# A change to a kernel

A Trainium2 kernel in raw Bass. Each change is traced through the code before it is run; then its result is given, and at the end why.

## The inputs

The reference program's inputs, by name, type and shape:

~~~text
x: float32 [16, 256, 256]
ctx_1024: float32 [16, 256, 256]
fside_Bx16xSxS2_0: float32 [16, 16, 256, 256]
L0_xattn_wq: float32 [256, 1024]
L0_xattn_bq: float32 [1024]
L0_xattn_wk: float32 [256, 1024]
L0_xattn_bk: float32 [1024]
L0_xattn_wv: float32 [256, 1024]
L0_xattn_bv: float32 [1024]
L0_xattn_wo: float32 [1024, 256]
L0_xattn_bo: float32 [256]
L0_xattn_ln_g: float32 [256]
L0_xattn_ln_b: float32 [256]
L1_xattn_Wq1: float32 [16, 256, 16]
L1_xattn_Wk1: float32 [16, 256, 16]
L1_xattn_Wv1: float32 [16, 256, 16]
L1_xattn_Wq2: float32 [16, 256, 16]
L1_xattn_Wk2: float32 [16, 256, 16]
L1_xattn_Wv2: float32 [16, 256, 16]
L1_xattn_ln1_g: float32 [256]
L1_xattn_ln1_b: float32 [256]
L1_xattn_ln2_g: float32 [256]
L1_xattn_ln2_b: float32 [256]
L1_xattn_ln3_g: float32 [256]
L1_xattn_ln3_b: float32 [256]
L1_xattn_fc1_w: float32 [256, 256]
L1_xattn_fc1_b: float32 [256]
L1_xattn_fc2_w: float32 [256, 256]
L1_xattn_fc2_b: float32 [256]
~~~

## The kernel

This version passes the check below. Parts that the changes do not touch are left out, as marked.

~~~python
import itertools
from contextlib import ExitStack
import numpy as np
import concourse.bass as bass
from concourse import mybir
P = 128
F32 = mybir.dt.float32
F32R = mybir.dt.float32r
BF16 = mybir.dt.bfloat16
I32 = mybir.dt.int32
ALU = mybir.AluOpType
ACT = mybir.ActivationFunctionType
AX = mybir.AxisListType
BIG = 1.0e30
LN_EPS0 = 1e-6
LN_EPS1 = 1e-5
NPT = 4
# ... lines 18 to 30 stand in the diff
""".split()
def step_name(s):
    part, rest = s.split(".")
    kind = rest.rstrip("0123456789")
    return part, (kind if part in "ab" else f"{part}.{kind}"), rest[len(kind):]
HEAD = """
x.ld x.in w.c0 x.qk0 w.c1 x.qk1 x.sc0 x.ex0 x.rc0 x.sc1 x.v0 w.c2 w.c3 x.v1 x.tn0 x.v2 x.qk2 x.ex1 w.ld x.v3
x.qk3 w.bo x.rc1 x.sc2 x.ex2 x.rc2 x.qk4 x.tn1 x.wg0 x.sc3 x.wg1 x.tn2 x.ex3 x.rc3 w.s0 x.ld:1 w.rs x.wg2 w.s1
x.sc4 x.qk5 w.s2 x.tn3 x.ex4 x.rc4 x.sc5 x.qk6 x.ex5 x.rc5 x.tn4 x.sc6 x.qk7 x.tn5 w.s3 x.wg3 x.sc7 x.ex6
x.in:1 x.pr0 x.ex7 x.rc6 w.s4 x.rc7 x.wg4 w.s5 x.wg5 x.ld:2 x.qk0:1 x.tn6 w.s6 x.qk1:1 x.wg6 w.s7 x.tn7
# ... lines 41 to 81 stand in the diff
        "T": "", "cT": ("c0", "c1"), "q": "", "k": "", "first": "", "v": "", "len": "", "mT": "01", "Bw": "0123",
        "z": ("z0", "z1"), "f.T": "", "f.h": "", "f.o": ("o0", "o1")}
SCORES = {"x.sc": "01234567", "A": "01234567"}
PAIRS = {"x.tn": "01234567", "Bt": "01234567"}
SLOTS = {**SCORES, **PAIRS}
NSLOT = 4
NORMS = {"x.ln": "", "z": "", "f.o": ""}
CASTS = {"x.in": ("xT", "cT"), "T": "", "cT": ("c0", "c1"), "f.T": ""}
LAYERS = ("q", "k", "first", "v", "z", "cT", "ld")
def uses_of(s, kinds):
    part, name, number = step_name(s)
    if name not in kinds:
        return []
    if isinstance(kinds[name], tuple):
        return [f"{part}.{use}" for use in kinds[name]]
    return [s] if number in kinds[name] else []
class Plan:
    def __init__(self, batches):
        def pairs(tokens):
            return [(t.split(":")[0], int((t.split(":") + ["0"])[1])) for t in tokens]
        lagged = pairs(SCHEDULE)
        self.batches = batches
        lags = [lag for _, lag in lagged]
        first, last = pairs(HEAD), [(s, batches - 1 - left) for s, left in pairs(TAIL)]
        listed = {*first, *last}
        self.order = first + [(s, i - lag) for i in range(min(lags), batches + max(lags)) for s, lag in lagged
                              if 0 <= i - lag < batches and (s, i - lag) not in listed] + last
        self.at = {step: k for k, step in enumerate(self.order)}
        steps = {(s, j) for s, _ in lagged for j in range(batches)} | {(s, j) for s, j in pairs(HEAD) if s[0] == "w"}
        assert set(self.order) == steps and len(self.order) == len(steps)
        self.work, self.scores, self.pairs, self.norms, self.casts = map(
            self.places, (WORK, SCORES, PAIRS, NORMS, CASTS))
        self.bank, self.nth, self.before = {}, {}, {}
# ... lines 115 to 132 left out
        self.contexts = [("x.cT" if s == "x.ld" else "b.c1", j) for s, j in self.order if s in ("x.ld", "b.ld")]
        self.ends = [[k for k in self.pairs if k[0][2:] == f"Bt{4 * g + 3}"] for g in range(2)]
        self.weighed = [k for k in self.work if k[0][2:] == "Bw3"]
# ... lines 136 to 140 left out
    def check(self):
        at, all_ = self.at, range(self.batches)
        def ordered(*steps):
            places = [at[s] for s in steps if 0 <= s[1] < self.batches]
            assert places == sorted(places), steps
# ... lines 146 to 150 left out
        for j in all_:
            ordered(("x.ld", j - 1), ("x.ld", j), ("x.in", j), ("x.v0", j), ("x.v1", j), ("x.v2", j), ("x.v3", j), ("x.wg0", j))
            ordered(("a.n", j - NX), ("x.ld", j))
        ordered(("w.c0", 0), ("x.qk0", 0))
        ordered(("w.c1", 0), ("x.v0", 0))
        ordered(("w.c2", 0), ("x.qk4", 0))
        ordered(*((f"w.c{k}", 0) for k in range(4)), ("w.ld", 0), *((f"w.s{k}", 0) for k in range(8)), ("w.in", 0), ("a.T", 0))
        ordered(("w.c3", 0), ("w.bo", 0), ("w.rs", 0), ("x.pr0", 0))
        for j in range(self.batches):
            ordered(("x.tn0", j), ("x.qk4", j), ("x.tn2", j))
            ordered(("x.sc0", j), ("x.v0", j))
            ordered(("b.z", j), ("b.n", j), ("f.st", j), ("b.z", j + 1))
            ordered(("x.sc7", j), ("x.in", j + 1))
            ordered(("x.wg3", j), ("x.pr0", j), ("x.wg4", j))
            ordered(("x.pr1", j), ("x.wg0", j + 1))
            ordered(("x.wg7", j), ("x.v0", j + 1))
            ordered(("x.in", j), *((f"x.qk{p}", j) for p in range(8)), ("x.in", j + 1))
            for s in ("sc", "ex", "rc", "tn"):
                ordered(*((f"x.{s}{p}", j) for p in range(8)), (f"x.{s}0", j + 1))
            ordered(*((f"x.wg{p}", j) for p in range(8)), ("x.pr1", j), ("x.ln", j), ("x.n", j), ("a.T", j))
            for p in range(8):
                ordered(*((f"x.{s}{p}", j) for s in ("qk", "sc", "ex", "rc", "tn", "wg")))
                ordered((f"x.rc{p}", j), (f"x.sc{(p + 2) % 8}", j + (p + 2) // 8))
                k = (p + 2) % 8, j + (p + 2) // 8
                ordered((f"x.sc{p}", j), (f"x.qk{k[0]}", k[1]))
                ordered((f"x.tn{p}", j), (f"x.sc{k[0]}", k[1]))
            ordered(("a.z", j), ("x.ln", j + 1))
            ordered(("a.n", j), ("b.T", j), ("b.z", j))
            ordered(("b.z", j), ("a.z", j + 2))
            ordered(("b.z", j), ("b.n", j), ("f.T", j), ("f.h", j), ("f.o", j), ("f.n", j), ("b.z", j + 1))
            ordered(("f.n", j), ("f.st", j), ("f.h", j + 1))
            ordered(("b.ld", j), ("b.T", j), ("b.cT", j), ("b.ld", j + 1))
        for (s, j), (o, i) in itertools.pairwise(self.contexts):
            assert at["x.in" if s[0] == "x" else "b.cT", j] < at["x.ld" if o[0] == "x" else "b.ld", i], (s, j)
        for a, b in ((s, t) for s in "abf" for t in "abf" if s != t):
            for j in all_:
                ends = {"a": ["a.q", "a.k", "a.v"], "b": ["b.q"], "f": ["f.h"]}[a]
                for i in all_:
                    if at[f"{a}.T", j] < at[f"{b}.T", i]:
                        assert all(at[e, j] < at[f"{b}.T", i] for e in ends), (a, b, j, i)
        for j in all_:
            for i in all_:
                if at["b.cT", j] < at["f.h", i]:
                    assert max(at["b.k", j], at["b.v", j]) < at["f.h", i], (j, i)
                else:
                    assert at["f.o", i] < at["b.cT", j], (j, i)
        ends = {"x.ln": "x.n", "a.z": "a.n", "b.z": "b.n", "f.o": "f.n"}
        rows = list(self.norms)
        for (s, j), (t, i) in zip(rows, rows[NN:]):
            assert at[ends[s], j] < at[t, i], (s, j, t, i)
        layers = sorted(((m, j) for m in "ab" for j in all_), key=lambda k: at[f"{k[0]}.q", k[1]])
        for (m, j), (o, i) in itertools.pairwise(layers + [layers[-1]][:0]):
            def then(s, t):
                assert at[f"{m}.{s}", j] < at[f"{o}.{t}", i], (m, j, s, t)
            for s, t in (("q", "q"), ("k", "k"), ("first", "q"), ("first", "k"), ("len", "first"), ("v", "len"), ("Bw3", "v"),
                         ("z", "Bw0"), ("z", "z"), ("n", "z"), ("A7", "A0")):
# ... lines 207 to 213 stand in the diff
            for s in (("q", "qs0", "qs1"), ("first", "ks0", "ks1"), ("k", "ks0")):
                ordered(*((f"{m}.{t}", j) for t in s))
            for s in ("A", "Bt", "sm")[:2 + (m == "a")]:
                ordered(*((f"{m}.{s}{p}", j) for p in range(8)))
            if m == "a":
                for p in range(8):
# ... lines 220 to 226 stand in the diff
    B, S, D = x.shape
    H = fside.shape[1]
    DK0 = 64
    DK1 = D // H
    C = D // P
    NP = H // 2
    E0 = H * DK0
    SPLIT = 3 * DK1
    HP = P // 2
    assert S == 2 * P and C == 2 and H == 16 and DK1 == 16
    plan = Plan(B)
    work, scores, pairs, norms, casts = plan.work, plan.scores, plan.pairs, plan.norms, plan.casts
    stack = ExitStack()
    with stack:
        def sb(name, shape, dt=F32):
            return stack.enter_context(nc.sbuf_tensor(name, shape, dt))
        def sem(name):
            return stack.enter_context(nc.semaphore(name))
        W0 = {n: [sb(f"w0{n}_{p}", [P, C, E0], F32R) for p in ("hi", "lo")] for n in "qkv"}
        Wo = [sb(f"w0o_{p}", [P, E0 // P, D], F32R) for p in ("hi", "lo")]
        W1 = {n: [sb(f"w1{n}_{p}", [P, C, D], F32R) for p in ("hi", "lo")] for n in w1}
        bv_col = sb("bv_col", [P, E0 // P])
        bv_parts = [sb(f"bv_{p}", [P, E0 // P], F32R) for p in ("hi", "lo")]
        rows = sb("rows", [P, len(vec1), D])
        row = {n: rows[:, k, :] for k, n in enumerate(vec1)}
        bq_col = sb("bq_col", [P, NP])
        bk_col = sb("bk_col", [P, NP])
        fb_col = sb("fb_col", [P, C])
        ident = sb("ident", [P, P])
# ... lines 256 to 259 left out
        sel_one = sb("sel_one", [P, NP])
        sel = sb("sel", [P, NP])
# ... lines 262 to 278 left out
        ctx_T = [sb(f"ctx_T_{p}", [P, NP // 2, S], F32R) for p in ("hi", "lo")]
# ... lines 280 to 288 left out
        QS1 = sb("QS1", [P, NP, S], F32R)
        KS1 = sb("KS1", [P, NP, S], F32R)
# ... lines 291 to 295 left out
        rows1 = sb("rows1", [P, 2, S], F32R)
        drop = rows1[32:32 + NP]
        max_row = [rows1[0:NP, g, :] for g in range(2)]
# ... lines 299 to 305 left out
        st = sb("st", [P, 2, 6])
# ... lines 307 to 329 left out
        work_free = [sem(f"work_free{n}") for n in range(2 * NSLOT)]
        a_full = [sem(f"a_full{n}") for n in range(2)]
        a_free = [sem(f"a_free{n}") for n in range(2)]
        cast_done = sem("cast_done")
        shifted = sem("shifted")
        weights_exp = sem("weights_exp")
        rec0_ready = sem("rec0_ready")
        ctx_hi = sem("ctx_hi")
        sc_full = sem("sc_full")
        exp_done = sem("exp_done")
        causal_done = sem("causal_done")
        stats_ready = sem("stats_ready")
        veps_ready = sem("veps_ready")
        rstd_ready = sem("rstd_ready")
        x_norm = sem("x_norm")
        a_norm = sem("a_norm")
        b_norm = sem("b_norm")
        f_norm = sem("f_norm")
        cm_ready = sem("cm_ready")
        q0_ready = sem("q0_ready")
        q0blk_ready = sem("q0blk_ready")
        sel_ready = sem("sel_ready")
        qhi_ready = sem("qhi_ready")
        khi_ready = sem("khi_ready")
        k1_ready = sem("k1_ready")
        drop_ready = sem("drop_ready")
        q_stored = sem("q_stored")
        k_stored = sem("k_stored")
        drop_stored = sem("drop_stored")
        drop_in = [sem(f"drop_in{g}") for g in range(2)]
# ... lines 360 to 373 stand in the diff
        loaded = slice(64 - SPLIT, 64 + SPLIT)
        drop_at = (64 - SPLIT - 2, 64 + SPLIT)
        max_at = (64 - SPLIT - 1, 64 + SPLIT + 1)
        SCALE0 = 0.5 / float(DK0) ** 0.5
        SCALE1 = 1.0 / float(DK1) ** 0.5
        def wait_at_least(eng, signal, value):
            if value > 0:
                eng.wait_ge(signal, value)
        def wait_read(eng, *uses):
            last = {}
            for use in uses:
                last[plan.bank[use]] = max(plan.nth[use] + 1, last.get(plan.bank[use], 0))
            for n, count in last.items():
                eng.wait_ge(work_free[n], count)
        def wait_released(eng, use):
            holders = plan.before[use]
            wait_read(eng, *(last for last in holders if last in work))
            for last in holders:
                if last in pairs:
                    eng.wait_ge(exp_done, pairs[last] + 1)
                elif last in scores:
                    for a in range(2):
                        eng.wait_ge(a_free[a], scores[last] + 1)
        def work_of(use):
            return SCa[plan.bank[use] // 2][:, plan.bank[use] % 2]
        def wait_work_free(eng, use):
            wait_released(eng, use)
            return work_of(use)
        def wait_work_full(eng, use):
# ... lines 403 to 413 left out
        def layer(kind, m, j):
            return plan.layers[kind][f"{m}.{kind}", j]
# ... lines 416 to 420 left out
        halves = [slice(0, E0 // 2), slice(E0 // 2, E0)]
# ... lines 422 to 435 left out
        def _(sp):
            def load_vector(dst, src, loaded):
                sp.dma_start(dst, src, allow_slow_non_contiguous=True).then_inc(loaded, 16)
            def load_weight(n):
                sp.dma_start(staged[n], weight_list[n][0]).then_inc(weights_in[n], 16)
            def load_column(col, m, loaded):
                load_vector(col[:, :], vec0[m].rearrange("(j r) -> r j", r=P), loaded)
            def bias(p, j):
                sp.dma_start(ring[:, p % NR], fside[j, 2 * p:2 * p + 2].rearrange("a (h q) k -> q a h k", q=P))\
                    .then_inc(bias_in[p % NR], 16)
            def load_context(use, j):
                n = plan.contexts.index(use)
                if n > 0:
                    wait_work_full(sp, plan.contexts[n - 1])
                sp.dma_start(c_nat[:, :, :], ctx_in[j].rearrange("(h p) d -> p h d", p=P)).then_inc(c_in, 16)
            def load(j):
                wait_at_least(sp, a_norm, j - NX + 1)
                sp.dma_start(x_nat[:, j % NX], x[j].rearrange("(h p) d -> p h d", p=P)).then_inc(x_in, 16)
                load_context(("x.cT", j), j)
            def turn_x(j, p):
                if (p + NR) // NP + j < B:
                    sp.wait_ge(sc_full, pairs[f"x.tn{p}", j] + 1)
                    bias((p + NR) % NP, j + (p + NR) // NP)
            def load_keep(m, j):
                load_context(("b.c1", j), j)
            def store_part(which, part, slots, n, stored):
                for c in slots:
                    sp.dma_start(scratch[n % 2, which, :, c * DK1:(c + 1) * DK1].rearrange("g d j t -> (d j) g t"),
                                 qk_parts[:, which, part]).then_inc(stored, 16)
            def queries(m, j):
                n = layer("q", m, j)
                for g in range(2):
                    wait_at_least(sp, stacks_in[g], 16 * STACK_LOADS * (n - 1))
                sp.wait_ge(qhi_ready, n + 1)
                store_part(0, 0, (0, 2), n, q_stored)
                wait_read(sp, (f"{m}.q", j))
                store_part(0, 1, (1,), n, q_stored)
            def keys(m, j):
                n = layer("k", m, j)
                sp.wait_ge(khi_ready, n + 1)
                store_part(1, 0, (0, 1), n, k_stored)
                wait_read(sp, (f"{m}.k", j))
                store_part(1, 1, (2,), n, k_stored)
            def drops(m, j):
                n = layer("first", m, j)
                sp.wait_ge(drop_ready, n + 1)
                sp.dma_start(drop_scratch[n % 2].rearrange("g j t -> j g t"), drop[:, :].bitcast(F32)).then_inc(drop_stored, 16)
            def stack_queries(m, j, g):
                n, half = layer("q", m, j), slice(4 * g, 4 * g + 4)
                if n > 0:
                    sp.wait_ge(sc_full, pairs[plan.ends[g][n - 1]] + 1)
                sp.wait_ge(q_stored, 48 * n + 48)
                sp.dma_start(QS1[loaded, half].bitcast(F32), stacked[n % 2, 0, :, half]).then_inc(stacks_in[g], 16)
                sp.dma_start(QS1[max_at[0]:max_at[0] + 1, half].bitcast(F32), KS1[0:1, half].bitcast(F32))\
                    .then_inc(stacks_in[g], 16)
            def stack_keys(m, j, g):
                n, half = layer("first", m, j), slice(4 * g, 4 * g + 4)
                sp.wait_ge(k_stored, 48 * n + 48)
                sp.dma_start(KS1[loaded, half].bitcast(F32), stacked[n % 2, 1, :, half]).then_inc(stacks_in[g], 16)
                sp.wait_ge(drop_stored, 16 * n + 16)
# ... lines 496 to 510 stand in the diff
            def first_weights(j):
                load_weight(0)
                load_weight(1)
                load_column(bq_col, "bq", qk_bias_in)
                load_column(bk_col, "bk", qk_bias_in)
                load_weight(2)
                bias(0, 0)
                load_weight(3)
                bias(1, 0)
                for n in range(4, 8):
                    load_weight(n)
                load_column(bv_col, "bv", vectors_in)
                load_column(fb_col, "fb", vectors_in)
                load_vector(row["bo"], vec1["bo"].partition_broadcast(P), vectors_in)
                for m in vec1:
                    if m != "bo":
                        load_vector(row[m], vec1[m].partition_broadcast(P), rows_in)
            def small_weights(j):
                sp.wait_ge(stacks_cleared, 1)
                sp.dma_start(KS1[max_at[0]:max_at[0] + 1].bitcast(F32), QS1[0:1].bitcast(F32)).then_inc(max_ones_in, 16)
                sp.wait_ge(max_ones_in, 16)
            def load_small_weights(j):
                sp.wait_ge(split_ready, len(weight_list))
                for (dram, _), dst in zip(weight_list1, staged1):
# ... lines 535 to 541 stand in the diff
            g = nc.gpsimd
            n = [0]
            def step(ins):
                n[0] += 1
                ins.then_inc(pool_step, 1)
                pool.wait_ge(pool_step, n[0])
            step(g.memset(ones[:, :], 1.0))
            step(g.memset(ident[:, :], 0.0))
            step(g.affine_select(out=ident[:, :], in_=ident[:, :], compare_op=ALU.not_equal, fill=1.0,
                                 base=0, pattern=[[-1, P]], channel_multiplier=1))
            step(g.memset(mask_q[:, :], -BIG))
            step(g.memset(pick[:, :], 0.0))
            for r in (slice(0, HP), slice(HP, P)):
                step(g.affine_select(out=mask_q[r], in_=mask_q[r], compare_op=ALU.is_gt, fill=0.0,
                                     base=0, pattern=[[1, P]], channel_multiplier=-1))
                step(g.affine_select(out=pick[r], in_=pick[r], compare_op=ALU.not_equal, fill=1.0,
                                     base=HP, pattern=[[-1, P + HP]], channel_multiplier=1))
            step(g.iota(numbers[:, 0], [[1, S]], base=0, channel_multiplier=0))
            step(g.tensor_copy(key_row[:, :], numbers[:, 0]))
            step(g.iota(numbers[:, 0, 0:2], [[P, 2]], base=0, channel_multiplier=1))
            step(g.tensor_copy(key_col[:, :], numbers[:, 0, 0:2]))
            g.memset(neg_half[:, :], -0.5).then_inc(consts_ready, 1)
            pool.wait_ge(consts_ready, 1)
            step(g.memset(QS1[:, :, :].bitcast(F32), 1.0))
            step(g.memset(KS1[0:64].bitcast(F32), 0.0))
            g.memset(KS1[64:P].bitcast(F32), 1.0).then_inc(stacks_cleared, 1)
            pool.wait_ge(stacks_cleared, 1)
            def scale_bias(j, n):
                if n > 0:
                    return
# ... lines 572 to 583 left out
            def normalise(j, p):
                pool.wait_ge(rec0_ready, NP * j + p + 1)
# ... lines 586 to 603 left out
            def first_query(m, j):
                pool.wait_ge(q0_ready, layer("q", m, j) + 1)
# ... lines 606 to 608 left out
            run({"w.c": scale_bias, "w.rs": first_residual, "x.in": lambda j: residual(j) if j > 0 else None, "x.rc": normalise, "sm": causal, "q": first_query,
                 "x.ln": lambda j: power("x.ln", j, LN_EPS0), "z": lambda m, j: power(f"{m}.z", j, LN_EPS1),
                 "f.o": lambda j: power("f.o", j, LN_EPS1)})
        @block.scalar
        def _(act):
# ... lines 614 to 625 left out
            def cast_inputs(j):
                cast(T1x, ("x.xT", j))
                cast(T2x, ("x.cT", j))
# ... lines 629 to 657 left out
            def exps(pair, scale):
                n = pairs[pair]
                act.wait_ge(sc_full, n + 1)
                cols = slice(0, S + P if pair[0][0] == "a" else 2 * S)
                s.activation(PTa[:, n % NPT, :, cols], slot_of(pair)[:, :, cols], ACT.Exp, scale=scale)\
                    .then_inc(exp_done, 1)
            def query_part(m, j):
                n = layer("q", m, j)
# ... lines 666 to 669 left out
            def keys(m, j):
                n = layer("k", m, j)
# ... lines 672 to 683 left out
            run({"x.in": cast_inputs, "x.ex": weights_x, "x.wg": context_x, "T": lambda m, j: cast(T1, (f"{m}.T", j)), "cT": cast_masked, "f.T": lambda j: cast(T1, ("f.T", j)),
# ... lines 685 to 688 left out
        def _(dve):
# ... lines 690 to 707 left out
            def centre(use, src, gain):
                for h in range(2):
                    mark(v.bn_stats(st[:, h], src[:, h]))
# ... lines 711 to 714 left out
                v.bn_aggr(mv[:, k, 0], st[:, 0])
                v.bn_aggr(mv[:, k, 1], st[:, 1]).then_inc(stats_ready, 1)
# ... lines 717 to 727 left out
            def transposed_inputs(j):
                split(T1x, ("x.xT", j))
                split(T2x, ("x.cT", j))
            def score(j, p):
                slot = p % NR
                w = slot_of((f"x.sc{p}", j))
                dve.wait_ge(bias_in[slot], 16 * (NP // NR) * j + 16 * (p // NR) + 16)
# ... lines 735 to 742 left out
            def reciprocals(j, p):
                dve.wait_ge(weights_exp, NP * j + p + 1)
                v.reciprocal(rec0[:, p % NR], sums[:, p % NR]).then_inc(rec0_ready, 1)
            def context_rest(j, p):
                use = f"x.wg{p}", j
                w = wait_work_full(dve, use)
                dve.wait_ge(ctx_hi, NP * j + p + 1)
# ... lines 750 to 757 left out
            def norm_x(j):
                centre(("x.ln", j), x_nat[:, j % NX], "ln_g")
            def scale_x(j):
                scale(("x.ln", j), x_nat[:, j % NX], x_nat[:, j % NX], "ln_b", x_norm)
# ... lines 762 to 779 left out
            def query_part(m, j):
                use = f"{m}.q", j
                n = layer("q", m, j)
# ... lines 783 to 787 left out
            def key_part(m, j):
                use = f"{m}.k", j
                n = layer("k", m, j)
# ... lines 791 to 793 left out
            def lengths(m, j):
                use = f"{m}.first", j
                n = layer("first", m, j)
# ... lines 797 to 805 left out
                for gr in range(2):
                    ins = v.tensor_scalar(sel_len[:, NP * gr:NP * (gr + 1)], sel[:, :], length[:, gr:gr + 1], 1.0,
# ... lines 808 to 810 left out
                for gr in range(2):
                    ins = v.tensor_scalar(drop[:, gr], key_row[32:32 + NP, :], length[32:32 + NP, gr:gr + 1], -BIG,
# ... lines 813 to 817 left out
                for kh in range(2):
                    ins = v.tensor_scalar(keep[:, kh], w[:, 0:H], key_col[:, kh:kh + 1], None, ALU.is_gt)
                freed(ins, use)
            def values(m, j):
                wait_read(dve, (f"{m}.len", j))
                n = layer("v", m, j)
                use = f"{m}.v", j
                w = wait_work_full(dve, use)
                if n > 0:
                    wait_work_full(dve, plan.weighed[n - 1])
                freed(v.tensor_tensor(V1[:, :, :, 0:DK1],
                                      w[:, :].rearrange("p (k h d) -> p k h d", k=2, d=DK1),
                                      keep[:, :, :].unsqueeze(3).broadcast_to([P, 2, H, DK1]), ALU.mult), use)
                v.tensor_copy(V1[:, :, :, DK1:], keep[:, :, :].unsqueeze(3).broadcast_to([P, 2, H, DK1]))\
                    .then_inc(v1_ready, 1)
            def maxima(m, j, p):
                n = scores[f"{m}.A{p}", j] + 1
                w = slot_of((f"{m}.A{p}", j))
                blocks, width = (3, P) if m == "a" else (2, S)
                for gr in range(2):
                    dve.wait_ge(a_full[gr], n)
                    v.tensor_reduce(out=neg_max[:, 0:blocks, 8 * (p // 4) + 4 * gr + p % 4], in_=w[:, gr, 0:blocks * width]
                                    .rearrange("p (h t) -> p h t", h=blocks), axis=AX.X, op=ALU.max, negate=True)\
                        .then_inc(a_free[gr], 1)
                if m == "a" and p % 4 == 3:
                    for gr in range(2):
                        dve.wait_ge(a_free[gr], n)
                    half = slice(8 * (p // 4), 8 * (p // 4) + 8)
                    v.tensor_tensor(neg_max[:, 1, half], neg_max[:, 1, half], neg_max[:, 2, half], ALU.min)\
                        .then_inc(max_ready, 1)
# ... lines 848 to 854 stand in the diff
                                  else (xa[:, j % 2], mask1[:, j % 2], xb))
                if m == "b":
                    wait_at_least(dve, out_stored, 16 * j)
                for h in range(2):
                    use = f"{m}.z{h}", j
                    w = wait_work_full(dve, use)
                    zz = w[:, :].rearrange("p (u g e) -> p g u e", g=2, e=32)
                    rr = rec1[:, :].rearrange("p (g u) -> p g u", g=2)
                    step(v.reciprocal(rr, zz[:, :, :, DK1]))
                    freed(v.tensor_tensor(tmp[:, h].rearrange("p (g u d) -> p g u d", g=2, d=DK1),
                                          zz[:, :, :, 0:DK1],
                                          rr.unsqueeze(3).broadcast_to([P, 2, NP, DK1]), ALU.mult), use)
                    wait_read(dve, use)
                    mark(v.scalar_tensor_tensor(dst[:, h], tmp[:, h], mask[:, h:h + 1], src[:, h],
                                                ALU.mult, ALU.add))
                wait_steps()
                centre((f"{m}.z", j), dst, ("ln1_g", "ln2_g")["ab".index(m)])
            def scale_attention(m, j):
                if m == "a":
                    scale(("a.z", j), xa[:, j % 2], xa[:, j % 2], "ln1_b", a_norm)
                    dve.wait_ge(a_norm, j + 1)
                else:
                    scale(("b.z", j), xb, xb, "ln2_b", b_norm)
                    dve.wait_ge(b_norm, j + 1)
            def hidden(j):
                use = "f.h", j
                w = wait_work_full(dve, use)[:, :].rearrange("p (c t) -> p c t", c=C)
                for c in range(C):
                    mark(v.tensor_scalar(tmp[:, c], w[:, c], fb_col[:, c:c + 1], 0.0, ALU.add, ALU.max))
                wait_steps()
# ... lines 885 to 908 left out
            def output_bias(j):
                dve.wait_ge(consts_ready, 1)
                v.tensor_reduce(out=sel_one[:, :], in_=ident[:, :].rearrange("p (e j) -> p j e", j=NP), axis=AX.X,
# ... lines 912 to 915 left out
                v.tensor_copy(blk[:, :].rearrange("p (e j) -> p e j", j=NP),
                              sel_one[:, :].unsqueeze(1).broadcast_to([P, DK1, NP])).then_inc(sel_step, 1)
# ... lines 918 to 932 left out
            def small_weights(j):
                dve.wait_ge(split_ready, len(weight_list) + len(weight_list1))
            run({"x.in": transposed_inputs, "x.sc": score, "x.rc": reciprocals, "x.wg": context_rest,
                 "x.pr": add_projection,
                 "x.ln": norm_x, "x.n": scale_x, "T": transposed, "cT": masked_context, "q": query_part,
                 "first": lengths, "k": key_part, "len": kept, "v": values, "A": maxima, "mT": transposed_maxima,
                 "z": attention, "n": scale_attention, "f.T": lambda j: split(T1, ("f.T", j)), "f.h": hidden,
                 "f.o": norm_output, "f.n": scale_output, "w.c": lower_parts, "w.bo": output_bias,
                 "w.s": small_weight, "w.in": small_weights})
        @block.tensor
        def _(pe):
# ... lines 944 to 952 left out
            every = slice(None)
# ... lines 954 to 960 left out
            def transposed_inputs(j):
                pe.wait_ge(x_in, 16 * j + 16)
                transpose4(("x.xT", j), x_nat[:, j % NX])
                pe.wait_ge(c_in, 16 * plan.contexts.index(("x.cT", j)) + 16)
                transpose4(("x.cT", j), c_nat)
            def values_x(j, u):
# ... lines 967 to 970 left out
                wait_read(pe, ("x.cT", j))
                kh, half = u // 2, u % 2
                filled(product(w[:, :], [(cut(T2x, every, c, slice(kh * P, (kh + 1) * P)),
                                          cut(W0["v"], every, c, slice(512 * half, 512 * half + 512)))
                                         for c in range(C)]), use)
            def queries_keys_x(j, p):
# ... lines 977 to 980 left out
                if p == 0:
                    wait_read(pe, ("x.xT", j), ("x.cT", j))
                col = slice(p * P, (p + 1) * P)
# ... lines 984 to 987 left out
            def score(j, p):
                wait_read(pe, (f"x.qk{p}", j))
                w = wait_slot_free(pe, (f"x.sc{p}", j))
                for qh in range(2):
                    for a in range(2):
                        r = slice(DK0 * a, DK0 * a + DK0)
# ... lines 994 to 1006 left out
            def weigh_x(j, p):
# ... lines 1008 to 1013 left out
                for kh in range(2):
                    for a in range(2):
                        r = slice(DK0 * a, DK0 * a + DK0)
# ... lines 1017 to 1019 left out
            def project(j, v_):
# ... lines 1021 to 1023 left out
                for h in range(2):
                    ins = product(w[:, h * D:(h + 1) * D],
                                  [(cut(ctx_T, every, p % 4, slice(h * P, (h + 1) * P)), cut(Wo, every, p, every))
# ... lines 1027 to 1045 left out
            def grouped(use, weight, T, *T_uses):
                w = wait_work_free(pe, use)
                wait_read(pe, *T_uses)
                for gr in range(2):
                    ins = product(w[:, gr * S:(gr + 1) * S],
                                  [(cut(weight, every, c, slice(gr * P, (gr + 1) * P)), cut(T, every, c, every))
# ... lines 1052 to 1060 left out
            def first_scores(m, j):
                use = f"{m}.first", j
                pe.wait_ge(q0blk_ready, layer("q", m, j) + 1)
                pe.wait_ge(k1_ready, layer("k", m, j) + 1)
# ... lines 1065 to 1068 left out
            def lengths(m, j):
                use = f"{m}.len", j
                pe.wait_ge(sel_ready, layer("first", m, j) + 1)
                w = wait_work_free(pe, use)
                filled(t.matmul(w[:, 0:H], ones[:, :], sel_len[:, :], start=True, stop=True), use)
            def values(m, j):
                use = f"{m}.v", j
                w = wait_work_free(pe, use)
                T, T_uses, weight = ((T1, [("a.T", j)], W1["v1"]) if m == "a"
                                     else (T2, [("b.c0", j), ("b.c1", j)], W1["v2"]))
                wait_read(pe, *T_uses)
                for kh in range(2):
                    ins = product(w[:, kh * D:(kh + 1) * D],
                                  [(cut(T, every, c, slice(kh * P, (kh + 1) * P)), cut(weight, every, c, every))
                                   for c in range(C)])
                filled(ins, use)
            def rows_of(gr, with_maximum):
                return slice(0, 64) if gr == 0 else slice(64, max_at[1] + with_maximum)
            def score_maxima(m, j, p):
                if p % 4 == 0:
                    n = layer("first", m, j) + 1
                    pe.wait_ge(stacks_in[p // 4], 16 * STACK_LOADS * n)
                    pe.wait_ge(drop_in[p // 4], 32 * n)
                w = wait_slot_free(pe, (f"{m}.A{p}", j))
                for qh in range(2):
                    q = slice(qh * P, (qh + 1) * P)
# ... lines 1095 to 1104 left out
                    if m == "a":
                        for e in range(2):
                            for gr in range(2):
                                r = slice(HP * gr, HP * gr + HP)
# ... lines 1109 to 1113 left out
            def transposed_maxima(m, j, g):
                use = f"{m}.mT{g}", j
                n = scores[f"{m}.A{4 * g + 3}", j] + 1
# ... lines 1117 to 1122 left out
                for qh in range(2):
                    ins = t.transpose(w[0:NP, qh * P:(qh + 1) * P], neg_max[:, qh, 8 * g:8 * g + 8], ident[:, :])
                filled(ins, use)
            def turn(m, j, p):
                scores_t = wait_slot_free(pe, (f"{m}.Bt{p}", j))
                if p % 4 == 0:
                    pe.wait_ge(max_in[p // 4], 32 * (layer("first", m, j) + 1))
# ... lines 1130 to 1136 left out
            def weigh(m, j, u):
                use = f"{m}.Bw{u}", j
                n = [pairs[f"{m}.Bt{p}", j] for p in (2 * u, 2 * u + 1)]
                if u == 0:
                    pe.wait_ge(v1_ready, layer("v", m, j) + 1)
                if m == "a":
                    pe.wait_ge(causal_done, NP * j + 2 * u + 2)
# ... lines 1144 to 1146 left out
                for kh in range(2):
                    lo = P if m == "a" and kh == 1 else 0
                    for c in range(4):
                        r, gr = 32 * c, c % 2
                        ins = t.matmul(w[r:r + 32, lo:S], V1[:, kh, NP * gr + 2 * u + c // 2, :],
# ... lines 1152 to 1154 left out
            def outputs(m, j):
                for h in range(2):
                    use = f"{m}.z{h}", j
                    w = wait_work_free(pe, use)
                    if h == 0:
                        wait_read(pe, *((f"{m}.Bw{u}", j) for u in range(NP // 2)))
# ... lines 1161 to 1166 left out
            def hidden(j):
# ... lines 1168 to 1170 left out
                for c2 in range(C):
                    ins = product(w[:, c2 * S:(c2 + 1) * S],
                                  [(cut(W1["f1"], every, c, slice(c2 * P, (c2 + 1) * P)), cut(T1, every, c, every))
                                   for c in range(C)])
                filled(ins, use)
            def ffn_output(j):
                wait_read(pe, ("f.h", j))
                for h in range(2):
                    use = f"f.o{h}", j
                    w = wait_work_free(pe, use)
                    filled(product(w[:, 0:D],
                                   [(cut(T2, every, c, slice(h * P, (h + 1) * P)), cut(W1["f2"], every, c, every))
# ... lines 1183 to 1194 left out
            run({"x.in": transposed_inputs, "x.v": values_x, "x.qk": queries_keys_x, "x.sc": score,
                 "x.tn": turn_x, "x.wg": weigh_x, "x.pr": project,
                 "T": transposed, "cT": transposed_masked, "q": queries, "k": keys, "first": first_scores,
                 "v": values, "len": lengths, "A": score_maxima, "mT": transposed_maxima, "Bt": turn, "Bw": weigh,
                 "z": outputs, "f.T": transposed_stream, "f.h": hidden, "f.o": ffn_output, "w.bo": output_bias})
def kernel(x, ctx_1024, fside_Bx16xSxS2_0, **v):
# ... lines 1201 to 1213 left out
    for layer in "12":
        for n in "qk":
            arrays[f"w1{n}{layer}"] = groups_as_columns(a1[f"W{n}{layer}"])
        arrays[f"w1v{layer}"] = heads_as_columns(a1[f"Wv{layer}"])
# ... lines 1218 to 1227 left out
    dram = {n: nc.dram_tensor("in_" + n, a.shape, mybir.dt.from_np(a.dtype), kind="ExternalInput").ap()
# ... lines 1229 to 1231 left out
    out = nc.dram_tensor("out", x.shape, F32, kind="ExternalOutput").ap()
# ... lines 1233 to 1235 left out
~~~

## The check

Each version is built for the chip and then run in the instruction-level simulator with its race detector on. The run must end, and the outputs must be finite and agree with the reference within bounds. A version can fail by a data race, a semaphore race, a deadlock, NaN or inf, wrong values, a read of memory that it has not written, or a refusal by the build. The simulator fills memory that was never written with NaN and refuses most reads of bytes that still belong to an earlier tile.

## Change 1, to the kernel above

~~~diff
--- before.py
+++ after.py
@@ -18,13 +18,13 @@
 NN = 4
 NX = 3
 SCHEDULE = """
-x.ex4 a.A4:1 f.h:3 x.tn3 a.mT0:1 a.A5:1 a.mx0:1 x.rc4 x.wg1 x.wg2 b.T:2 x.qk6 f.o:3 a.Bt0:1 a.Bt1:1 a.sm0:1
+x.ex4 a.A4:1 f.h:3 x.tn3 a.mT0:1 a.A5:1 x.rc4 x.wg1 x.wg2 b.T:2 x.qk6 f.o:3 a.Bt0:1 a.Bt1:1 a.sm0:1
 x.sc5 x.tn4 x.wg3 b.cT:2 a.sm1:1 b.q:2 x.ex5 a.A6:1 a.A7:1 x.rc5 a.Bt2:1 b.k:2 x.qk7 a.Bw0:1 a.mT1:1 a.Bt3:1
-x.sc6 x.ld:-1 a.sm2:1 a.mx1:1 b.qs0:2 b.first:2 a.sm3:1 x.tn5 x.pr0 x.ex6 a.Bw1:1 f.n:3 x.wg4 b.ks0:2 a.Bt4:1
+x.sc6 x.ld:-1 a.sm2:1 b.qs0:2 b.first:2 a.sm3:1 x.tn5 x.pr0 x.ex6 a.Bw1:1 f.n:3 x.wg4 b.ks0:2 a.Bt4:1
 a.Bt5:1 x.sc7 x.in:-1 a.Bt6:1 x.wg5 a.sm4:1 a.Bt7:1 a.sm5:1 b.len:2 x.rc6 x.ex7 b.A0:2 b.A1:2 x.qk0:-1 b.qs1:2
-a.Bw2:1 a.sm6:1 b.ks1:2 x.rc7 b.A2:2 b.ld:1 x.tn6 b.A3:2 b.A4:2 a.sm7:1 x.qk1:-1 x.tn7 b.mT0:2 b.A5:2 b.mx0:2
+a.Bw2:1 a.sm6:1 b.ks1:2 x.rc7 b.A2:2 b.ld:1 x.tn6 b.A3:2 b.A4:2 a.sm7:1 x.qk1:-1 x.tn7 b.mT0:2 b.A5:2
 b.A6:2 x.wg6 a.Bw3:1 b.A7:2 x.sc0:-1 x.ex0:-1 x.sc1:-1 b.v:2 x.wg7 b.Bt0:2 b.Bt1:2 b.mT1:2 x.rc0:-1 a.z:1
-b.mx1:2 x.ex1:-1 x.pr1 x.qk2:-1 b.Bt2:2 b.Bt3:2 x.ln b.Bw0:2 x.rc1:-1 b.Bt4:2 x.qk3:-1 b.Bt5:2 b.Bw1:2 x.n
+x.ex1:-1 x.pr1 x.qk2:-1 b.Bt2:2 b.Bt3:2 x.ln b.Bw0:2 x.rc1:-1 b.Bt4:2 x.qk3:-1 b.Bt5:2 b.Bw1:2 x.n
 f.st:3 x.v0:-1 a.T b.Bt6:2 b.Bt7:2 b.Bw2:2 x.tn0:-1 x.tn1:-1 a.q a.k a.qs0 a.n:1 x.v1:-1 a.first b.Bw3:2
 x.sc2:-1 a.ks0 x.ex2:-1 x.sc3:-1 a.len x.qk4:-1 x.rc2:-1 b.z:2 x.ex3:-1 x.v2:-1 a.qs1 x.qk5:-1 b.n:2 x.tn2:-1
 a.v a.A0 a.ks1 a.A1 x.rc3:-1 x.v3:-1 a.A2 f.T:2 a.A3 x.sc4:-1 x.wg0:-1
@@ -41,41 +41,41 @@
 x.sc0:1 x.wg7 x.sc1:1 x.ex0:1 x.rc0:1 x.pr1 x.ex1:1 x.ln x.qk2:1 x.tn0:1 w.in x.rc1:1 x.qk3:1 x.n a.T x.sc2:1
 x.tn1:1 a.q a.k x.sc3:1 x.v0:1 a.first x.ex2:1 x.qk4:1 x.ex3:1 x.rc2:1 x.v1:1 x.rc3:1 a.qs0 a.ks0 x.tn2:1
 x.v2:1 a.len a.qs1 x.v3:1 x.tn3:1 a.A0 x.sc4:1 a.A1 x.wg0:1 a.A2 a.A3 a.ks1 x.ex4:1 a.v x.wg1:1 x.qk5:1
-x.rc4:1 x.wg2:1 a.mT0 x.sc5:1 x.ex5:1 a.A4 x.wg3:1 x.qk6:1 a.mx0 a.Bt0 a.Bt1 a.A5 a.sm0 a.sm1 x.qk7:1 x.tn4:1
-a.Bw0 x.rc5:1 a.A6 a.Bt2 a.sm2 a.A7 x.sc6:1 x.tn5:1 a.Bt3 a.sm3 a.mT1 x.ex6:1 a.mx1 x.rc6:1 x.pr0:1 x.wg4:1
+x.rc4:1 x.wg2:1 a.mT0 x.sc5:1 x.ex5:1 a.A4 x.wg3:1 x.qk6:1 a.Bt0 a.Bt1 a.A5 a.sm0 a.sm1 x.qk7:1 x.tn4:1
+a.Bw0 x.rc5:1 a.A6 a.Bt2 a.sm2 a.A7 x.sc6:1 x.tn5:1 a.Bt3 a.sm3 a.mT1 x.ex6:1 x.rc6:1 x.pr0:1 x.wg4:1
 a.Bt4 x.sc7:1 x.in:2 a.sm4 a.Bw1 x.ex7:1 x.wg5:1 a.Bt5 x.rc7:1 x.qk0:2 a.Bt6 x.tn6:1 a.sm5 x.qk1:2 a.sm6
 x.sc0:2 a.Bw2 a.Bt7 x.tn7:1 x.ex0:2 x.sc1:2 a.sm7 x.qk2:2 x.wg6:1 b.ld x.wg7:1 a.Bw3 x.rc0:2 a.z x.pr1:1
 x.ex1:2 x.qk3:2 x.ln:1 x.rc1:2 x.n:1 x.tn0:2 x.v0:2 x.v1:2 a.T:1 x.tn1:2 x.sc2:2 a.q:1 x.sc3:2 x.ex2:2 a.k:1
 x.qk4:2 x.ex3:2 a.qs0:1 x.rc2:2 a.first:1 x.v2:2 a.n x.qk5:2 x.rc3:2 x.v3:2 a.len:1 a.ks0:1 a.qs1:1 a.ks1:1
-a.v:1 b.T x.wg0:2 x.tn2:2 a.A0:1 a.A1:1 a.A2:1 a.A3:1 x.sc4:2 x.tn3:2 x.wg1:2 a.mT0:1 a.mx0:1 a.A4:1 a.A5:1
+a.v:1 b.T x.wg0:2 x.tn2:2 a.A0:1 a.A1:1 a.A2:1 a.A3:1 x.sc4:2 x.tn3:2 x.wg1:2 a.mT0:1 a.A4:1 a.A5:1
 x.ex4:2 x.rc4:2 x.sc5:2 x.qk6:2 x.wg2:2 a.Bt0:1 a.sm0:1 a.Bt1:1
 """.split()
 TAIL = """
 x.ex3:1 b.z:4 a.qs1:2 x.rc2:1 x.rc3:1 x.qk4:1 x.qk5:1 a.v:2 a.ks1:2 x.v2:1 a.A0:2 a.A1:2 x.v3:1 x.tn2:1 b.n:4
 a.A2:2 a.A3:2 a.A4:2 x.wg0:1 f.T:4 x.tn3:1 x.sc4:1 x.ex4:1 a.mT0:2 f.h:4 x.qk6:1 x.sc5:1 x.rc4:1 x.wg1:1
-a.mx0:2 a.Bt0:2 b.T:3 x.wg2:1 a.sm0:2 a.Bt1:2 x.ex5:1 f.o:4 b.q:3 b.cT:3 a.A5:2 x.tn4:1 x.wg3:1 a.Bt2:2
+a.Bt0:2 b.T:3 x.wg2:1 a.sm0:2 a.Bt1:2 x.ex5:1 f.o:4 b.q:3 b.cT:3 a.A5:2 x.tn4:1 x.wg3:1 a.Bt2:2
 x.rc5:1 x.ld a.sm1:2 b.k:3 x.qk7:1 x.sc6:1 a.A6:2 a.Bw0:2 a.A7:2 a.sm2:2 x.tn5:1 a.Bt3:2 b.qs0:3 a.mT1:2
-a.sm3:2 a.mx1:2 x.sc7:1 x.ex6:1 x.in x.ex7:1 x.rc6:1 b.first:3 x.pr0:1 x.wg4:1 a.Bw1:2 a.Bt4:2 a.Bt5:2 x.wg5:1
+a.sm3:2 x.sc7:1 x.ex6:1 x.in x.ex7:1 x.rc6:1 b.first:3 x.pr0:1 x.wg4:1 a.Bw1:2 a.Bt4:2 a.Bt5:2 x.wg5:1
 x.qk0 a.sm4:2 b.ks0:3 a.sm5:2 a.Bt6:2 b.A0:3 b.A1:3 x.qk1 x.tn6:1 x.rc7:1 a.Bw2:2 a.Bt7:2 a.sm6:2 b.qs1:3
-b.A2:3 x.wg6:1 b.A3:3 b.ks1:3 a.sm7:2 a.Bw3:2 x.sc0 b.mT0:3 x.tn7:1 a.z:2 b.len:3 b.mx0:3 x.wg7:1 x.ex0 b.A4:3
+b.A2:3 x.wg6:1 b.A3:3 b.ks1:3 a.sm7:2 a.Bw3:2 x.sc0 b.mT0:3 x.tn7:1 a.z:2 b.len:3 x.wg7:1 x.ex0 b.A4:3
 x.v0 f.n:4 x.sc1 x.qk2 b.A5:3 b.Bt0:3 x.rc0 x.pr1:1 x.ln:1 x.ex1 b.Bt1:3 b.v:3 x.n:1 x.rc1 x.v1 b.A6:3 b.A7:3
-b.Bw0:3 x.tn0 a.T:1 x.v2 x.tn1 b.mT1:3 a.n:2 a.q:1 b.mx1:3 b.Bt2:3 a.k:1 b.Bt3:3 x.sc2 x.v3 a.first:1 x.ex2
+b.Bw0:3 x.tn0 a.T:1 x.v2 x.tn1 b.mT1:3 a.n:2 a.q:1 b.Bt2:3 a.k:1 b.Bt3:3 x.sc2 x.v3 a.first:1 x.ex2
 x.qk3 a.qs0:1 a.ks0:1 x.rc2 x.wg0 x.wg1 b.Bt4:3 b.Bw1:3 b.Bt5:3 x.qk4 x.sc3 b.Bt6:3 b.Bt7:3 a.len:1 a.qs1:1
 a.ks1:1 b.Bw2:3 f.st:4 a.A0:1 a.A1:1 a.A2:1 x.ex3 b.Bw3:3 a.A3:1 x.rc3 a.v:1 x.tn2 b.z:3 x.tn3 a.mT0:1 x.sc4
-b.n:3 x.qk5 x.ex4 a.mx0:1 x.qk6 a.A4:1 a.A5:1 f.T:3 x.rc4 x.wg2 a.Bt0:1 x.sc5 a.A6:1 x.ex5 b.ld:2 f.h:3
-a.sm0:1 a.Bt1:1 a.sm1:1 x.rc5 x.wg3 a.A7:1 a.Bt2:1 b.T:2 a.Bw0:1 a.mT1:1 a.Bt3:1 a.mx1:1 x.tn4 a.sm2:1 x.tn5
+b.n:3 x.qk5 x.ex4 x.qk6 a.A4:1 a.A5:1 f.T:3 x.rc4 x.wg2 a.Bt0:1 x.sc5 a.A6:1 x.ex5 b.ld:2 f.h:3
+a.sm0:1 a.Bt1:1 a.sm1:1 x.rc5 x.wg3 a.A7:1 a.Bt2:1 b.T:2 a.Bw0:1 a.mT1:1 a.Bt3:1 x.tn4 a.sm2:1 x.tn5
 f.o:3 b.cT:2 x.sc6 b.q:2 x.qk7 b.k:2 a.sm3:1 x.pr0 b.qs0:2 f.n:3 x.ex6 b.first:2 a.Bw1:1 a.Bt4:1 x.rc6 a.Bt5:1
 x.wg4 a.sm4:1 x.sc7 a.sm5:1 a.Bt6:1 x.wg5 a.Bt7:1 a.Bw2:1 b.ks0:2 b.qs1:2 b.ks1:2 x.ex7 a.sm6:1 b.A0:2 b.A1:2
-b.A2:2 x.rc7 x.tn6 b.A3:2 b.A4:2 b.A5:2 x.wg6 b.mT0:2 x.tn7 b.mx0:2 b.A6:2 x.wg7 a.sm7:1 b.A7:2 b.len:2 f.st:3
-a.Bw3:1 a.z:1 b.Bt0:2 x.pr1 x.ln b.v:2 b.Bt1:2 b.Bt2:2 x.n b.Bt3:2 b.mT1:2 a.T b.Bw0:2 b.mx1:2 a.q a.k b.Bw1:2
+b.A2:2 x.rc7 x.tn6 b.A3:2 b.A4:2 b.A5:2 x.wg6 b.mT0:2 x.tn7 b.A6:2 x.wg7 a.sm7:1 b.A7:2 b.len:2 f.st:3
+a.Bw3:1 a.z:1 b.Bt0:2 x.pr1 x.ln b.v:2 b.Bt1:2 b.Bt2:2 x.n b.Bt3:2 b.mT1:2 a.T b.Bw0:2 a.q a.k b.Bw1:2
 b.Bt4:2 b.Bt5:2 a.first b.Bt6:2 a.qs0 b.Bt7:2 a.ks0 a.n:1 a.len b.Bw2:2 b.Bw3:2 b.z:2 a.A0 b.n:2 a.A1 a.v
-f.T:2 a.A2 a.A3 b.ld:1 f.h:2 a.qs1 a.ks1 a.mT0 b.T:1 a.mx0 a.A4 f.o:2 a.Bt0 a.Bt1 a.Bt2 b.cT:1 a.A5 b.q:1 a.A6
-a.A7 a.sm0 b.k:1 a.sm1 a.Bt3 a.mT1 a.mx1 a.sm2 b.qs0:1 b.first:1 a.Bw0 a.Bt4 b.len:1 a.sm3 a.Bw1 a.sm4 b.ks0:1
+f.T:2 a.A2 a.A3 b.ld:1 f.h:2 a.qs1 a.ks1 a.mT0 b.T:1 a.A4 f.o:2 a.Bt0 a.Bt1 a.Bt2 b.cT:1 a.A5 b.q:1 a.A6
+a.A7 a.sm0 b.k:1 a.sm1 a.Bt3 a.mT1 a.sm2 b.qs0:1 b.first:1 a.Bw0 a.Bt4 b.len:1 a.sm3 a.Bw1 a.sm4 b.ks0:1
 f.n:2 a.Bt5 b.ld a.sm5 a.Bt6 a.Bt7 b.qs1:1 b.A0:1 b.A1:1 b.A2:1 a.sm6 b.A3:1 b.ks1:1 a.Bw2 b.A4:1 a.sm7
-b.mT0:1 b.A5:1 b.A6:1 b.mx0:1 b.A7:1 a.Bw3 b.v:1 b.Bt0:1 f.st:2 a.z b.mT1:1 b.Bt1:1 b.Bt2:1 b.mx1:1 b.Bt3:1
+b.mT0:1 b.A5:1 b.A6:1 b.A7:1 a.Bw3 b.v:1 b.Bt0:1 f.st:2 a.z b.mT1:1 b.Bt1:1 b.Bt2:1 b.Bt3:1
 b.Bw0:1 b.Bw1:1 a.n b.T b.cT b.Bt4:1 b.q b.Bt5:1 b.Bt6:1 b.k b.Bw2:1 b.Bt7:1 b.first b.qs0 b.Bw3:1 b.ks0 b.qs1
-b.len b.z:1 b.v b.n:1 b.A0 b.ks1 b.A1 b.A2 b.A3 b.A4 f.T:1 b.mT0 b.A5 b.A6 b.mx0 b.A7 f.h:1 b.Bt0 b.Bt1 b.mT1
-b.Bt2 f.o:1 b.Bt3 b.mx1 b.Bw0 b.Bt4 f.n:1 b.Bt5 b.Bw1 b.Bt6 b.Bt7 b.Bw2 f.st:1 b.Bw3 b.z b.n f.T f.h f.o f.n
+b.len b.z:1 b.v b.n:1 b.A0 b.ks1 b.A1 b.A2 b.A3 b.A4 f.T:1 b.mT0 b.A5 b.A6 b.A7 f.h:1 b.Bt0 b.Bt1 b.mT1
+b.Bt2 f.o:1 b.Bt3 b.Bw0 b.Bt4 f.n:1 b.Bt5 b.Bw1 b.Bt6 b.Bt7 b.Bw2 f.st:1 b.Bw3 b.z b.n f.T f.h f.o f.n
 f.st
 """.split()
 WORK = {"w.bo": ("bo0", "bo1"), "x.in": ("xT", "cT"), "x.v": "0123", "x.qk": "01234567", "x.wg": "01234567", "x.pr": "01",
@@ -207,7 +207,7 @@
                 then(s, t)
             for g in range(2):
                 for s, t in ((f"ks{g}", f"qs{g}"), (f"Bt{4 * g + 3}", f"qs{g}"), (f"mT{g}", f"A{4 * g}"),
-                             (f"mx{g}", f"ks{g}"), (f"mx{g}", f"mT{g}"), (f"qs{g}", "q"), (f"ks{g}", "k")):
+                             (f"mT{g}", f"ks{g}"), (f"qs{g}", "q"), (f"ks{g}", "k")):
                     then(s, t)
         for m, j in layers:
             ordered(*((f"{m}.{s}", j) for s in ("T", "q", "k", "first", "len", "v", "Bw0")))
@@ -220,7 +220,7 @@
                     ordered(("a.Bt%d" % p, j), ("a.sm%d" % p, j), ("a.Bw%d" % (p // 2), j))
             for g in range(2):
                 half = range(4 * g, 4 * g + 4)
-                ordered(*((f"{m}.{s}", j) for s in [f"qs{g}", f"ks{g}"] + [f"A{p}" for p in half] + [f"mT{g}", f"mx{g}"] + [
+                ordered(*((f"{m}.{s}", j) for s in [f"qs{g}", f"ks{g}"] + [f"A{p}" for p in half] + [f"mT{g}"] + [
                     f"Bt{p}" for p in half] + ["Bw3", "z", "n"]))
             ordered(*((f"{m}.Bw{u}", j) for u in range(4)))
 def build(nc, x, ctx_in, fside, w0, vec0, w1, vec1, out):
@@ -360,14 +360,12 @@
         stacks_in = [sem(f"stacks_in{g}") for g in range(2)]
         v1_ready = sem("v1_ready")
         max_ready = sem("max_ready")
-        max_stored = [sem(f"max_stored{g}") for g in range(2)]
         stacks_cleared = sem("stacks_cleared")
         max_ones_in = sem("max_ones_in")
         max_in = [sem(f"max_in{g}") for g in range(2)]
         out_stored = sem("out_stored")
         dve_step = sem("dve_step")
         drop_scratch = nc.dram_tensor("drop_scratch", [2, 2, NP, S], F32).ap()
-        max_scratch = nc.dram_tensor("max_scratch", [2, 2, NP, S], F32).ap()
         scratch = nc.dram_tensor("scratch", [2, 2, 2, SPLIT, NP, S], F32).ap()
         STACK_LOADS = 3
         stacked = scratch.rearrange("n w g d j t -> n w (g d) j t")
@@ -496,15 +494,12 @@
                 for gr in range(2):
                     sp.dma_start(KS1[drop_at[gr]:drop_at[gr] + 1, half].bitcast(F32),
                                  drop_scratch[n % 2, gr, half].unsqueeze(0)).then_inc(drop_in[g], 16)
-            def store_maxima(m, j, g):
+            def stack_maxima(m, j, g):
+                half = slice(4 * g, 4 * g + 4)
                 wait_read(sp, (f"{m}.mT{g}", j))
-                sp.dma_start(max_scratch[layer("first", m, j) % 2, g], max_row[g].bitcast(F32)).then_inc(max_stored[g], 16)
-            def maxima(m, j, g):
-                n, half = layer("first", m, j), slice(4 * g, 4 * g + 4)
-                sp.wait_ge(max_stored[g], 16 * n + 16)
                 for gr in range(2):
                     sp.dma_start(QS1[max_at[gr]:max_at[gr] + 1, half].bitcast(F32),
-                                 max_scratch[n % 2, g, 4 * gr:4 * gr + 4].unsqueeze(0)).then_inc(max_in[g], 16)
+                                 max_row[g][4 * gr:4 * gr + 4].bitcast(F32).unsqueeze(0)).then_inc(max_in[g], 16)
             def output(j):
                 sp.wait_ge(f_norm, j + 1)
                 sp.dma_start(out[j].rearrange("(h p) d -> p h d", p=P), xb[:, :, :]).then_inc(out_stored, 16)
@@ -535,7 +530,7 @@
                     sp.dma_start(dst.rearrange("p (c n) -> p c n", c=C),
                                  dram.rearrange("(c p) n -> p c n", p=P)).then_inc(weights1_in, 16)
             run({"x.ld": load, "x.tn": turn_x, "ld": load_keep, "q": queries, "k": keys, "qs": stack_queries,
-                 "ks": stack_keys, "first": drops, "mT": store_maxima, "mx": maxima, "f.st": output, "w.c": lambda j, n: first_weights(j) if n == 0 else None, "w.ld": load_small_weights, "w.in": small_weights})
+                 "ks": stack_keys, "first": drops, "mT": stack_maxima, "f.st": output, "w.c": lambda j, n: first_weights(j) if n == 0 else None, "w.ld": load_small_weights, "w.in": small_weights})
             sp.wait_ge(out_stored, 16 * B)
         @block.gpsimd
         def _(pool):
@@ -848,7 +843,7 @@
             def transposed_maxima(m, j, g):
                 use = f"{m}.mT{g}", j
                 w = wait_work_full(dve, use)
-                wait_at_least(dve, max_stored[g], 16 * layer("first", m, j))
+                wait_at_least(dve, max_in[g], 32 * layer("first", m, j))
                 freed(v.tensor_copy(max_row[g], w[0:NP, 0:S]), use)
             def attention(m, j):
                 src, mask, dst = ((x_nat[:, j % NX], mask0[:, j % 4], xa[:, j % 2]) if m == "a"
~~~

### Trace

1. The diff, in order.
- SCHEDULE, HEAD and TAIL: every `mx0`/`mx1` token goes. The other tokens keep their order.
- `check`: `(mx, ks)` and `(mx, mT)` become `(mT, ks)`, and `mx{g}` leaves the per-half chain.
- Declarations: the semaphores `max_stored[0..1]` and the DRAM tensor `max_scratch` go.
- SP: `store_maxima` and `maxima` merge into `stack_maxima`, which moves `max_row[g]` directly into row `max_at[gr]` of QS1 and increments `max_in[g]`.
- SP's `run` table: `"mT": stack_maxima`, with no `mx` entry.
- DVE: the guard on overwriting `max_row[g]` changes from `max_stored[g]` at 16 per layer to `max_in[g]` at 32 per layer.

2. Does a token or name survive its removal? `assert set(self.order) == steps` builds `steps` from SCHEDULE for all batches, plus HEAD's w steps. A leftover `mx` in HEAD or TAIL would trip it. The unchanged list lines that are printed hold none, and each changed line loses its `mx` tokens. LAYERS, WORK, SLOTS and NORMS contain no `mx`. Among the printed dispatch tables only SP's had `mx`, so the token sets agree.

3. Do the new order assertions hold? In the old order `mT{g}` preceded `mx{g}`, and `mx{g}` preceded the next layer's `ks{g}`, so `mT{g}` precedes that `ks{g}` as well. The TAIL end shows `b.A3 b.A4 f.T:1 b.mT0 b.A5 b.A6 b.A7 f.h:1 b.Bt0`: A3, mT0, Bt0 is the required sequence. The chain `mT1`, `Bt4` also stands there. No new edge can fail where the old list satisfied the longer chain.

4. Is the source data complete when SP reads it? DVE runs `freed(v.tensor_copy(max_row[g], w[0:NP, 0:S]), use)`. SP runs `wait_read(sp, (f"{m}.mT{g}", j))`, which waits for `work_free[bank] >= nth + 1`. The old store used that same wait on these bytes. The body of `freed` is left out. Its pairing with `wait_read` is what `work_free` serves throughout, and an increment carried by the copy marks the copy's completion. The new DMAs are issued after it.

5. Run the reuse of `max_row[0]`. Layer n = 0: DVE's wait value is 0, so `wait_at_least` skips it. The copy completes and SP issues two DMAs, each adding 16 to `max_in[0]`, which reaches 32. Layer 1: DVE waits for 32, the sum of both DMAs in full, before overwriting. Layer 2 waits for 64. The last layer, with B batches and two attentions each, is n = 2B-1 and waits for 32(2B-1). The Trainium skill's DMA page warns that partial completions of concurrent DMAs can satisfy a shared count. Here each threshold equals everything issued so far, because the next pair waits on a copy that itself waits on this count. No partial value can imitate it.

6. Does PE's reader still get its count? `pe.wait_ge(max_in[p // 4], 32 * (layer("first", m, j) + 1))` at p = 0 or 4 asks for 32, 64 and so on. Two loads per layer produced that before and produce it now. The semaphore names and increments are unchanged.

7. Could the earlier DMA overwrite QS1 rows still being read? `max_at` is (64-48-1, 64+48+1) = (15, 113). In the maxima pass, gr 0 uses `slice(0, 64)`, so row 15 is an operand of A, and it must not change before A finishes for that half. The chain is: A matmul, `a_full`, the DVE `tensor_reduce`, the transposition of `neg_max` on PE, the DVE copy into `max_row[g]`, then SP's wait. All four A steps of half g feed the `neg_max` columns `8*g` to `8*g+7`, which that transposition reads. PE's wait there sits in left-out lines that the diff does not touch. The DRAM hop supplied none of this order.

8. Do other writes to rows 15 and 113 still fall in order? `stack_queries` resets row 15 from `KS1[0:1, half]` and adds to `stacks_in[g]`. PE waits for `16 * STACK_LOADS * n` before A, so the reset is complete before the maxima exist. For the next layer, `stack_queries` first waits for `sc_full` of `plan.ends[g][n - 1]`, the last Bt that reads the old maximum, and Bt itself waited for `max_in`. Row 113 lies outside `loaded`, which is 16 to 111.

9. Can SP now block in a cycle? The old `mT` entry had the same `wait_read` at the same queue position. The `max_stored` wait is gone and two DMAs are issued earlier. DVE's new wait depends on the previous layer's DMAs, which are already on SP's queue: `then(mT, A)` puts the previous `mT{g}` before this layer's A. No later SP command is needed.

10. Check the two operands. For gr = 0 the source is `max_row[0][0:4].bitcast(F32).unsqueeze(0)`, shape [1, 4, 256]. The destination is `QS1[15:16, 0:4]`, shape [1, 4, 256], one partition and 1024 contiguous floats. For gr = 1 the source is partitions 4 to 7 and the destination row 113. Rows 4*gr to 4*gr+3 match the old `max_scratch[n % 2, g, 4 * gr:4 * gr + 4]`. Both sides are fp32, so the SP queue performs no cast.

11. Is the source pattern legal? `unsqueeze(0)` puts a dimension of size 1 before the partition dimension, so the size-4 partition step is formally not leading. The Trainium skill's DMA page warns that an SBUF-side pattern which steps partitions in a non-leading dimension builds but is mis-addressed. If that applied literally, partition 0 would be read at 0, 2048, 4096 and 6144 bytes, beyond the 2048-byte row of `rows1`. Against it, the added dimension has extent 1 and contributes no movement. With it dropped, the source is four partitions by 256 elements with the partition first. The same page sizes a DMA by the slowest dimension that is not of size 1. Whether the unit dimension is dropped is not printed, so this point remains the principal risk.

12. Weighing: the semaphore counts, reuse of `max_row`, the QS1 readers and the schedule all close. The riskiest new access is the direct read of four partitions through `unsqueeze(0)`. Its ordering is closed by `wait_read(sp, (f"{m}.mT{g}", j))` and by DVE's `wait_at_least(dve, max_in[g], ...)`. Its addressing is sound if the leading unit dimension carries no meaning, and otherwise it would reach foreign bytes. The forecast is a pass, with marked doubt on that pattern.

Verdict before the run: it passes the check (chance of passing: 57 in 100).

### Result

The version was refused by the build.

~~~text
ValueError: I-149: neuron-cc cannot compile the DMA traced at kernel.py:501. Its source access pattern on rows1 is [[1, 1], [512, 4], [1, 256]] ([step, count] in elements, after Bass reshaped it to match the other side), starting at element 0. Dim 0 has a step of 1, but dim 0 on SB visits partitions, which are 512 elements apart in this tensor. To stay inside one partition, make that partition dim 0 with a count of 1 and put the steps in later dims, for example tile[p : p + 1, :].rearrange("o (a b) -> o a b", b=...). To visit several partitions, step a multiple of 512 elements, or issue one DMA for each step of dim 0.
  line 1229, in kernel: r = run_bass_kernel_spmd(nc, [{"in_" + n: a for n, a in arrays.items()}], core_ids=[0])
~~~

## Trying a fix

Step 11 found it: `unsqueeze(0)` on `max_row[g][4*gr:4*gr+4]` makes the refused `[[1, 1], [512, 4], [1, 256]]`; 512 is the partition step of `rows1`. One DMA per source partition needs no reshape; eight loads raise each layer's `max_in` count to 128 at both waits.

~~~diff
--- before.py
+++ after.py
@@ -496,9 +496,9 @@
                                  drop_scratch[n % 2, gr, half].unsqueeze(0)).then_inc(drop_in[g], 16)
             def stack_maxima(m, j, g):
-                half = slice(4 * g, 4 * g + 4)
                 wait_read(sp, (f"{m}.mT{g}", j))
-                for gr in range(2):
-                    sp.dma_start(QS1[max_at[gr]:max_at[gr] + 1, half].bitcast(F32),
-                                 max_row[g][4 * gr:4 * gr + 4].bitcast(F32).unsqueeze(0)).then_inc(max_in[g], 16)
+                for r in range(NP):
+                    at = max_at[r // 4]
+                    sp.dma_start(QS1[at:at + 1, 4 * g + r % 4, :].bitcast(F32),
+                                 max_row[g][r:r + 1].bitcast(F32)).then_inc(max_in[g], 16)
             def output(j):
                 sp.wait_ge(f_norm, j + 1)
@@ -844,5 +844,5 @@
                 use = f"{m}.mT{g}", j
                 w = wait_work_full(dve, use)
-                wait_at_least(dve, max_in[g], 32 * layer("first", m, j))
+                wait_at_least(dve, max_in[g], 16 * NP * layer("first", m, j))
                 freed(v.tensor_copy(max_row[g], w[0:NP, 0:S]), use)
             def attention(m, j):
@@ -1122,5 +1122,5 @@
                 scores_t = wait_slot_free(pe, (f"{m}.Bt{p}", j))
                 if p % 4 == 0:
-                    pe.wait_ge(max_in[p // 4], 32 * (layer("first", m, j) + 1))
+                    pe.wait_ge(max_in[p // 4], 16 * NP * (layer("first", m, j) + 1))
                 for kh in range(2):
                     lo = P if m == "a" and kh == 1 else 0
~~~

Each DMA now has one partition and 256 elements on both sides, so no dimension steps partitions outside dim 0. Rows 0 to 3 go to row 15 and rows 4 to 7 to row 113, as before. Each layer issues eight loads, 128 counts, and both waits ask for all of them. The main risk is a second fault behind the build refusal, such as an order that the DRAM copy once supplied; the traced waits make that unlikely. Chance of passing: 85 in 100.

The patched version passed the check.

The run confirms that the eight one-partition loads, with both `max_in` waits at `16 * NP` per layer, pass the check; it was not run on a chip. The patch cures the fault: each source partition is now named in dim 0. It keeps the direct move out of `max_row[g]` and gives up only the change's two DMAs per half for eight. The try's eight loads and 128 counts hold for each half, on its own `max_in[g]`; a layer has two halves and issues sixteen loads. The rows and the counts were not tested apart.

## Why change 1 failed

The rule that decides is the message's: dim 0 of an SBUF pattern visits the partitions, and a count of 1 there does not excuse its step. The Trainium skill's DMA page agrees that the partition comes from dim 0 alone. Before the change, the same `unsqueeze(0)` stood on `max_scratch[n % 2, g, 4 * gr:4 * gr + 4]`, a DRAM operand, which has no partition dim.

On a chip. The build refuses this version, so no program exists and nothing reaches a chip.

The trace in hindsight. Step 11 went wrong in its weighing. It found the exact operand, the unit dimension before the partition dimension and the page's warning, then set against them that "the added dimension has extent 1 and contributes no movement". It borrowed support from the rule that picks the slowest dimension that is not of size 1, but that rule settles how many DMA engines take part and says nothing of which dim names partitions. Step 12 let the forecast of a pass rest on the same assumption.

The printed lines were enough to doubt the pattern, though they do not show that the build refuses it: `rows1 = sb("rows1", [P, 2, S], F32R)` gives the partition step, and comparing with the removed line would have shown that `unsqueeze(0)` had moved from a DRAM operand to an SBUF one. Step 10 judged the shape [1, 4, 256] and the float count, but not which dim carried the partitions.

The counts in steps 5 and 6 and the order in steps 7 and 8 stand on recount, with step 7 resting on PE's wait in left-out lines; the patched version scales the counts to eight loads per half.

To carry over. When a change replaces a DRAM operand of a DMA, source or destination, by an SBUF one, write out the [step, count] list and check that dim 0 is the partition dim. A leading `unsqueeze(0)` that suited DRAM puts the partitions in a later dim.
